# A change to a kernel

A Trainium2 kernel in raw Bass. Each change is traced through the code before it is run; then its result is given, and at the end why.

## The inputs

From the reference program:

~~~python
kernel_name = 'mk_decoder_postln_d4_seqx_r8_5c126a'
~~~

The reference program's inputs, by name, type and shape:

~~~text
x: float32 [8, 128, 128]
ctx_768: float32 [8, 77, 96]
mask_BxS_bf1: bool [8, 128]
mask_BxS2_bf1: bool [8, 77]
L0_attn_Wq: float32 [128, 128]
L0_attn_Wk: float32 [128, 128]
L0_attn_Wv: float32 [128, 128]
L0_xattn_Wq: float32 [128, 1024]
L0_xattn_Wk: float32 [96, 1024]
L0_xattn_Wv: float32 [96, 1024]
L0_xattn_Wo: float32 [1024, 128]
L0_xattn_bo: float32 [128]
L0_ffn_W1: float32 [128, 512]
L0_ffn_b1: float32 [512]
L0_ffn_A1: float32 [3, 128, 8]
L0_ffn_B1: float32 [3, 8, 512]
L0_ffn_R1: float32 [128, 3]
L0_ffn_W2: float32 [512, 128]
L0_ffn_b2: float32 [128]
L0_ffn_A2: float32 [3, 512, 8]
L0_ffn_B2: float32 [3, 8, 128]
L0_ffn_R2: float32 [512, 3]
L1_attn_qkv_w: float32 [384, 128]
L1_attn_qkv_b: float32 [384]
L1_attn_proj_w: float32 [128, 128]
L1_attn_proj_b: float32 [128]
L1_xattn_Wq: float32 [128, 1024]
L1_xattn_Wk: float32 [96, 1024]
L1_xattn_Wv: float32 [96, 1024]
L1_xattn_Wo: float32 [1024, 128]
L1_xattn_bo: float32 [128]
L1_ffn_clip_x: float32 [1]
L1_ffn_clip_down: float32 [1]
L1_ffn_w_gate: float32 [352, 128]
L1_ffn_w_up: float32 [352, 128]
L1_ffn_w_down: float32 [128, 352]
L2_attn_Wq: float32 [128, 128]
L2_attn_Wk: float32 [128, 128]
L2_attn_Wv: float32 [256, 128]
L2_attn_Wg: float32 [256, 128]
L2_attn_Wo: float32 [128, 256]
L2_attn_g_norm_w: float32 [64]
L2_xattn_Wq: float32 [128, 128]
L2_xattn_Wk: float32 [96, 128]
L2_xattn_Wv: float32 [96, 128]
L2_xattn_W_film_in: float32 [128, 256]
L2_xattn_b_film_in: float32 [256]
L2_xattn_W_film_out: float32 [128, 256]
L2_xattn_b_film_out: float32 [256]
L2_xattn_g_norm_in: float32 [128]
L2_xattn_b_norm_in: float32 [128]
L2_xattn_g_norm_out: float32 [128]
L2_xattn_b_norm_out: float32 [128]
L2_xattn_g_ffn: float32 [128]
L2_xattn_b_ffn: float32 [128]
L2_xattn_W1: float32 [128, 512]
L2_xattn_b1: float32 [512]
L2_xattn_W2: float32 [512, 128]
L2_xattn_b2: float32 [128]
L2_xattn_log_dt: float32 [128]
L2_xattn_A_re: float32 [128, 64]
L2_xattn_A_im: float32 [128, 64]
L2_xattn_C_re: float32 [128, 64]
L2_xattn_C_im: float32 [128, 64]
L2_xattn_D_skip: float32 [128]
L2_xattn_mod_gate: float32 []
L2_ffn_Wg: float32 [16, 128]
L2_ffn_We_gate: float32 [16, 64, 128]
L2_ffn_We_up: float32 [16, 64, 128]
L2_ffn_We_down: float32 [16, 128, 64]
L2_ffn_Ws_gate: float32 [256, 128]
L2_ffn_Ws_up: float32 [256, 128]
L2_ffn_Ws_down: float32 [128, 256]
L2_ffn_Wsg: float32 [1, 128]
L3_attn_wq: float32 [128, 128]
L3_attn_wk: float32 [128, 128]
L3_attn_wv: float32 [128, 128]
L3_attn_wo: float32 [128, 128]
L3_xattn_Wq: float32 [128, 512]
L3_xattn_Wk: float32 [96, 512]
L3_xattn_Wv: float32 [96, 512]
L3_xattn_Wo: float32 [512, 128]
L3_xattn_bo: float32 [128]
L3_ffn_W_r: float32 [128, 128]
L3_ffn_W_k: float32 [128, 128]
L3_ffn_W_v: float32 [128, 128]
L3_ffn_mu_r: float32 [128]
L3_ffn_mu_k: float32 [128]
~~~

## The kernel

This version passes the check below. Parts that the changes do not touch are left out, as marked.

~~~python
from contextlib import ExitStack
import concourse.bass as bass
from concourse import mybir
F32 = mybir.dt.float32
ALU = mybir.AluOpType
ACT = mybir.ActivationFunctionType
AX = mybir.AxisListType.X
B, S, D = 8, 128, 128
SK, DC = 77, 96
SLOTS = range(4)
HALVES = B // len(SLOTS)
GH = 8
# ... lines 13 to 15 left out
QMAX = 127.0
ROUND = 12582912.0
TWO_PI = 6.283185307179586
TWO_PI_HI = 6.28125
# ... lines 20 to 26 stand in the diff
    "l0f_ar1": (128, 27), "l0f_w1": (128, 512), "l0f_b1": (25, 512),
    "l0f_ar2": (128, 108), "l0f_w2": (128, 512), "l0f_b2": (25, 128),
    "l1a_w": (128, 384), "l1a_wp": (128, 128), "l1a_block": (128, 128),
    "l1x_wq": (128, 1024), "l1x_wk": (96, 1024), "l1x_wv": (96, 1024), "l1x_wo": (128, 1024),
# ... lines 31 to 33 left out
LATE = {
# ... lines 35 to 46 left out
    "ones_row": (1, 128), "cols": (128, 24), "heads": (128, 4), "l1f_downT": (128, 384),
# ... lines 48 to 69 left out
def st_norm(p):
    return f"pe:{p}cent act:{p}sq pe:{p}var act:{p}lnv act:{p}rstd dve:{p}x".split()
def st_l0a():
    return """pe:l0a.proj act:l0a.qkv pe:l0a.logits dve:l0a.max act:l0a.exp dve:l0a.rsum dve:l0a.probs
        pe:l0a.probsT act:l0a.probsTc pe:l0a.av dve:l0a.y""".split()
def st_cross(p, heads):
    steps = []
    for g in range(heads // GH):
        q = f"{p}.{g}."
        steps += f"""pe:{q}q act:{q}qc pe:{q}k dve:{q}kc act:{q}kca pe:{q}v act:{q}vc pe:{q}scores dve:{q}max dve:{q}sub
            act:{q}exp dve:{q}sum dve:{q}rsum pool:{q}norm pe:{q}probsT act:{q}probsTa dve:{q}probsTb pe:{q}av
            act:{q}out""".split()
    return steps + [f"pe:{p}.wo", f"dve:{p}.y"]
def st_mole():
# ... lines 84 to 90 stand in the diff
def st_flow():
    return """pe:l1a.qkv act:l1a.expqk act:l1a.lnqk act:l1a.qk dve:l1a.sumse dve:l1a.mix act:l1a.vc
        pe:l1a.in_out dve:l1a.recip dve:l1a.qr dve:l1a.kr dve:l1a.sums2e dve:l1a.mix2 pe:l1a.conserved
        dve:l1a.clip act:l1a.expsink dve:l1a.clip2 dve:l1a.srcmax act:l1a.expsrc act:l1a.lnsink act:l1a.sink
        dve:l1a.srcr dve:l1a.vcomp pe:l1a.kvT act:l1a.kvTc pe:l1a.kv dve:l1a.kvm pe:l1a.av
        dve:l1a.o pe:l1a.proj dve:l1a.y""".split()
def st_ffn_up():
    return """dve:l1f.q1 dve:l1f.q2 dve:l1f.q3 pe:l1f.gu act:l1f.silu dve:l1f.h dve:l1f.hmax""".split()
def st_ffn_down():
    return "dve:l1f.r1 dve:l1f.r2 dve:l1f.r3 pe:l1f.down dve:l1f.y".split()
def st_ret():
    return """pe:l2a.qk pe:l2a.vg dve:l2a.cos dve:l2a.sin act:l2a.vgc pool:l2a.rot pool:l2a.qheads act:l2a.expg act:l2a.lng act:l2a.sig
        pe:l2a.scores dve:l2a.decayed pool:l2a.gn pool:l2a.gw pe:l2a.o act:l2a.sq dve:l2a.ms act:l2a.lnms act:l2a.rms
# ... lines 104 to 121 stand in the diff
def st_l3a():
    return """pe:l3a.proj act:l3a.v dve:l3a.cos dve:l3a.sin pool:l3a.rot pe:l3a.logits dve:l3a.max dve:l3a.nmax
        act:l3a.exp dve:l3a.rsum dve:l3a.probs pe:l3a.probsT act:l3a.probsTc pe:l3a.av act:l3a.out pe:l3a.wo
        dve:l3a.y""".split()
def st_mixffn():
    return """dve:l3f.shift dve:l3f.mix pe:l3f.rk act:l3f.expr dve:l3f.relu act:l3f.ka act:l3f.lnr act:l3f.r
        pe:l3f.wv dve:l3f.o dve:l3f.y""".split()
def st_store():
    return ["pe:out.T", "act:out.c", "sp:out.stored"]
class Events:
    def __init__(self, sems, skew, *sublayers):
        self.sems, self.skew, self.where, self.ranks = sems, skew, {}, {}
        self.total = {}
        for step in sum(sublayers, []):
            eng, n = step.split(":")
# ... lines 137 to 140 left out
        self.last = {}
    def rank(self, name):
        return self.ranks[name]
    def value(self, eng, n, s):
        return (n + s // 4 * self.total[eng]) * (16 if eng == "sp" else 1)
    def after(self, name, s):
        eng, n = self.where[name]
        return self.sems[eng][s % 4], self.value(eng, n, s)
    def done(self, name, s):
        eng, n = self.where[name]
        assert self.last.get((eng, s), 0) == n - 1, f"{name} is out of order"
        self.last[eng, s] = n
        return self.sems[eng][s % 4], 16 if eng == "sp" else 1
# ... lines 154 to 169 left out
class Memory:
    def __init__(self, nc, ctx):
# ... lines 172 to 184 left out
        self.carried = sb("carried", [128, B, 384])
        self.work = sb("work", [128, 4, 3280])
        self.y = HALVES * [sb(f"y{s}", [128, S]) for s in SLOTS]
        self.sq = HALVES * [sb(f"sq{s}", [128, S]) for s in SLOTS]
        self.rstd = HALVES * [sb(f"rstd{s}", [128, S]) for s in SLOTS]
# ... lines 190 to 198 left out
        self.ps = HALVES * [ctx.enter_context(nc.psum_tensor(f"ps{s}", [128, 2, 512], F32)) for s in SLOTS]
    def col(self, name):
        return self.w["cols"][:, COL[name]:COL[name] + 1]
def build(nc, dram, out, taps_dram, y_dram):
    with ExitStack() as ctx:
        M = Memory(nc, ctx)
        W = M.w
        mm, tr = nc.tensor.matmul, nc.tensor.transpose
        V = nc.vector
        G = nc.gpsimd
# ... lines 209 to 225 left out
        def A(s):
            return M.ps[s][:, 0, :]
        def Bk(s):
            return M.ps[s][:, 1, :]
        def wk(s, a, n, rows=128):
            return M.work[0:rows, s % 4, a:a + n]
        def sm(s, a, n, rows=128):
            return M.small[s][0:rows, a:a + n]
        def bc(ap, shape):
            return ap.broadcast_to(shape)
        def r3(ap, a):
            return ap.rearrange("p (a b) -> p a b", a=a)
        table = {"exp_ln": False}
        def act_fn(out, src, func, **kw):
            if func in (ACT.Silu, ACT.Gelu, ACT.Sin):
                table["exp_ln"] = False
            elif func in (ACT.Exp, ACT.Ln) and not table["exp_ln"]:
                nc.scalar.preload_act_table_set("natural_log_exp_and_others")
                table["exp_ln"] = True
            return nc.scalar.activation(out, src, func, **kw)
        def norm_pe(pe, E, s, p, y):
            yield E.rank(p + "cent")
            pe.wait_ge(*E.after(y, s))
            mm(A(s)[:, 0:128], W["center"], M.y[s][:, :], start=True, stop=True).then_inc(*E.done(p + "cent", s))
            yield E.rank(p + "var")
            pe.wait_ge(*E.after(p + "sq", s))
            mm(A(s)[:, 128:256], W["mean"], M.sq[s][:, :], start=True, stop=True).then_inc(*E.done(p + "var", s))
        def norm_act(act, E, s, p):
            yield E.rank(p + "sq")
            act.wait_ge(*E.after(p + "cent", s))
            act_fn(M.sq[s][:, :], A(s)[:, 0:128], ACT.Square).then_inc(*E.done(p + "sq", s))
            yield E.rank(p + "lnv")
            act.wait_ge(*E.after(p + "var", s))
            act_fn(M.rstd[s][:, :], A(s)[:, 128:256], ACT.Ln, bias=M.eps[:, 0:1]).then_inc(*E.done(p + "lnv", s))
            yield E.rank(p + "rstd")
            act.wait_ge(*E.after(p + "lnv", s))
            act_fn(M.rstd[s][:, :], M.rstd[s][:, :], ACT.Exp, scale=-0.5).then_inc(*E.done(p + "rstd", s))
        def norm_dve(dve, E, s, p):
            yield E.rank(p + "x")
            dve.wait_ge(*E.after(p + "rstd", s))
            V.tensor_tensor(M.x[s][:, :], A(s)[:, 0:128], M.rstd[s][:, :], ALU.mult).then_inc(*E.done(p + "x", s))
# ... lines 267 to 320 left out
        def cross_pe(pe, E, s, p, heads, x):
            if s == 0:
                pe.wait_ge(loaded[p], count[p])
            for g in range(heads // GH):
# ... lines 325 to 343 left out
                pe.wait_ge(*E.after(q + "qc", s))
# ... lines 345 to 347 left out
                pe.wait_ge(*E.after(q + "kc", s))
# ... lines 349 to 351 left out
                pe.wait_ge(*E.after(q + "vc", s))
# ... lines 353 to 355 left out
                last.then_inc(*E.done(q + "scores", s))
# ... lines 357 to 371 left out
            pe.wait_ge(*E.after(f"{p}.{heads // GH - 1}.out", s))
# ... lines 373 to 377 left out
        def cross_act(act, E, s, p, heads):
            for g in range(heads // GH):
# ... lines 380 to 382 left out
                act_fn(wk(s, 0, 512), A(s), ACT.Copy).then_inc(*E.done(q + "qc", s))
                yield E.rank(q + "kca")
                act.wait_ge(*E.after(q + "k", s))
                act_fn(k_pairs(s)[DH:, :, 1, :], r3(Bk(s)[DH:, 0:4 * SK], 4), ACT.Copy).then_inc(*E.done(q + "kca", s))
                yield E.rank(q + "vc")
                act.wait_ge(*E.after(q + "v", s))
                act_fn(wk(s, 512, 512, SK), A(s)[0:SK, :], ACT.Copy).then_inc(*E.done(q + "vc", s))
                yield E.rank(q + "exp")
                act.wait_ge(*E.after(q + "sub", s))
                act_fn(wk(s, 1024, GH * SK), wk(s, 1024, GH * SK), ACT.Exp, scale=DH ** -0.5)\
                    .then_inc(*E.done(q + "exp", s))
                yield E.rank(q + "probsTa")
                act.wait_ge(*E.after(q + "probsT", s))
                act_fn(wk(s, 0, 512, SK), A(s)[0:SK, :], ACT.Copy).then_inc(*E.done(q + "probsTa", s))
                yield E.rank(q + "out")
                act.wait_ge(*E.after(q + "av", s))
                act_fn(wk(s, 1640 + g * 512, 512), A(s), ACT.Copy).then_inc(*E.done(q + "out", s))
        def cross_dve(dve, E, s, p, heads):
            for g in range(heads // GH):
                q = f"{p}.{g}."
                scores = M.ps[s][:, :, 0:4 * SK].rearrange("p a (h k) -> p a h k", h=4)
# ... lines 404 to 406 left out
                V.tensor_copy(k_pairs(s)[0:DH, :, 0, :], r3(Bk(s)[0:DH, 0:4 * SK], 4)).then_inc(*E.done(q + "kc", s))
                yield E.rank(q + "max")
                dve.wait_ge(*E.after(q + "scores", s))
                V.tensor_reduce(r3(sm(s, 0, GH), 2), scores, AX, ALU.max).then_inc(*E.done(q + "max", s))
# ... lines 411 to 416 left out
                dve.wait_ge(*E.after(q + "exp", s))
                V.tensor_reduce(sm(s, 8, GH), r3(probs, GH), AX, ALU.add).then_inc(*E.done(q + "sum", s))
                yield E.rank(q + "rsum")
                dve.wait_ge(*E.after(q + "sum", s))
                V.reciprocal(sm(s, 16, GH), sm(s, 8, GH)).then_inc(*E.done(q + "rsum", s))
# ... lines 422 to 428 left out
        def cross_pool(pool, E, s, p, heads):
            for g in range(heads // GH):
                q = f"{p}.{g}."
                yield E.rank(q + "norm")
                pool.wait_ge(*E.after(q + "rsum", s))
# ... lines 434 to 436 left out
        def mole_pe(pe, E, s, x):
            if s == 0:
                pe.wait_ge(loaded["l0f"], count["l0f"])
            for k, chunks, at in (("1", 1, 0), ("2", 4, 128)):
                q = f"l0f.{k}."
                gz = A(s)[:, 0:27] if k == "1" else Bk(s)[:, 128:155]
# ... lines 443 to 447 left out
                last.then_inc(*E.done(q + "gz", s))
                yield E.rank(q + "zT")
                pe.wait_ge(*E.after(q + "zg", s))
                tr(Bk(s)[0:25, 256:384], wk(s, 0, 25), ident).then_inc(*E.done(q + "zT", s))
                yield E.rank(q + "base")
                pe.wait_ge(*E.after(q + "zTc", s))
# ... lines 454 to 465 left out
        def mole_act(act, E, s):
            for k in "12":
                q = f"l0f.{k}."
                yield E.rank(q + "exp")
                gz = A(s)[:, 0:27] if k == "1" else Bk(s)[:, 128:155]
                act.wait_ge(*E.after(q + "max", s))
                act_fn(sm(s, 4, 3), gz[:, 24:27], ACT.Exp, bias=sm(s, 0, 1), accum_out=sm(s, 1, 1))\
# ... lines 473 to 479 stand in the diff
                    act_fn(wk(s, 160, 512), A(s), ACT.Relu).then_inc(*E.done(q + "relu", s))
        def mole_dve(dve, E, s, x):
            for k in "12":
                q = f"l0f.{k}."
# ... lines 484 to 504 stand in the diff
        def flow_pe(pe, E, s, x):
            if s == 0:
                pe.wait_ge(loaded["l1a"], count["l1a"])
# ... lines 508 to 533 left out
        def flow_act(act, E, s):
# ... lines 535 to 545 left out
            act_fn(wk(s, 128, 128), wk(s, 128, 128), ACT.Exp, scale=-1.0, accum_out=sm(s, 1, 1))\
                .then_inc(*E.done("l1a.qk", s))
            yield E.rank("l1a.vc")
            act_fn(wk(s, 256, 128), A(s)[:, 256:384], ACT.Identity, bias=M.col("l1a_bv")).then_inc(*E.done("l1a.vc", s))
# ... lines 550 to 562 left out
            act_fn(wk(s, 1024, 128), wk(s, 1024, 128), ACT.Exp, scale=-1.0).then_inc(*E.done("l1a.sink", s))
            yield E.rank("l1a.kvTc")
            act.wait_ge(*E.after("l1a.kvT", s))
            act_fn(wk(s, 1152, 256), A(s)[:, 0:256], ACT.Copy).then_inc(*E.done("l1a.kvTc", s))
        def flow_dve(dve, E, s, x):
            yield E.rank("l1a.sumse")
            dve.wait_ge(*E.after("l1a.qk", s))
# ... lines 570 to 580 left out
            V.scalar_tensor_tensor(wk(s, 640, 128), wk(s, 0, 128), 1.0, wk(s, 640, 128), ALU.mult, ALU.mult,
                                   accum_out=sm(s, 4, 1)).then_inc(*E.done("l1a.qr", s))
            yield E.rank("l1a.kr")
            V.scalar_tensor_tensor(wk(s, 768, 128), wk(s, 128, 128), 1.0, wk(s, 768, 128), ALU.mult, ALU.mult,
                                   accum_out=sm(s, 5, 1)).then_inc(*E.done("l1a.kr", s))
# ... lines 586 to 602 left out
            V.tensor_reduce(sm(s, 8, 1), wk(s, 896, 128), AX, ALU.max, negate=True).then_inc(*E.done("l1a.srcmax", s))
# ... lines 604 to 608 left out
            dve.wait_ge(*E.after("l1a.vc", s))
# ... lines 610 to 635 left out
        def ffn_up_dve(dve, E, s):
# ... lines 637 to 649 left out
            V.tensor_tensor(M.carried[:, s, :], wk(s, 128, 384), Bk(s)[:, 0:384], ALU.mult).then_inc(*E.done("l1f.h", s))
# ... lines 651 to 661 left out
        def ffn_down_dve(dve, E, s):
# ... lines 663 to 671 left out
            V.tensor_scalar(wk(s, 0, 384), wk(s, 0, 384), -QMAX - 1.0, M.maxima[:, 18:19], ALU.max, ALU.mult)\
                .then_inc(*E.done("l1f.r3", s))
# ... lines 674 to 676 left out
        def ret_pe(pe, E, s, x):
# ... lines 678 to 684 left out
            last.then_inc(*E.done("l2a.qk", s))
# ... lines 686 to 689 left out
            mm(A(s), wk(s, 640, 128), wk(s, 2560, 512), start=True, stop=True).then_inc(*E.done("l2a.scores", s))
# ... lines 691 to 706 left out
        def ret_act(act, E, s):
            yield E.rank("l2a.vgc")
            act.wait_ge(*E.after("l2a.vg", s))
            act_fn(wk(s, 768, 512), Bk(s), ACT.Copy).then_inc(*E.done("l2a.vgc", s))
            yield E.rank("l2a.expg")
            act.wait_ge(*E.after("l2a.vgc", s))
            act_fn(wk(s, 2048, 256), wk(s, 1024, 256), ACT.Exp, scale=-1.0).then_inc(*E.done("l2a.expg", s))
# ... lines 714 to 718 left out
            act_fn(wk(s, 2048, 256), wk(s, 2048, 256), ACT.Exp, scale=-1.0).then_inc(*E.done("l2a.sig", s))
            yield E.rank("l2a.sq")
            act.wait_ge(*E.after("l2a.o", s))
            act_fn(wk(s, 1792, 256), Bk(s)[:, 0:256], ACT.Square).then_inc(*E.done("l2a.sq", s))
            yield E.rank("l2a.lnms")
            act.wait_ge(*E.after("l2a.ms", s))
            act_fn(sm(s, 4, 4), sm(s, 0, 4), ACT.Ln, scale=1.0 / 64, bias=M.eps[:, 0:1]).then_inc(*E.done("l2a.lnms", s))
            yield E.rank("l2a.rms")
            act.wait_ge(*E.after("l2a.lnms", s))
            act_fn(sm(s, 8, 4), sm(s, 4, 4), ACT.Exp, scale=-0.5).then_inc(*E.done("l2a.rms", s))
            yield E.rank("l2a.ogTc")
            act.wait_ge(*E.after("l2a.ogT", s))
            act_fn(wk(s, 2560, 256), A(s)[:, 0:256], ACT.Copy).then_inc(*E.done("l2a.ogTc", s))
        def rotate_dve(dve, E, s, p, qk, tab):
            yield E.rank(p + "cos")
            a = A(s).rearrange("p (j w n) -> p j w n", j=2, w=2)
            dve.wait_ge(*E.after(qk, s))
# ... lines 736 to 742 left out
        def rotate_pool(pool, E, s, p):
            yield E.rank(p + "rot")
            pool.wait_ge(*E.after(p + "sin", s))
            G.tensor_tensor(wk(s, 512, 256), wk(s, 0, 256), wk(s, 256, 256), ALU.add).then_inc(*E.done(p + "rot", s))
        def ret_dve(dve, E, s, x):
# ... lines 748 to 751 left out
            dve.wait_ge(*E.after("l2a.scores", s))
            V.tensor_tensor(wk(s, 1280, 512), A(s), W["l2a_decay"], ALU.mult).then_inc(*E.done("l2a.decayed", s))
            yield E.rank("l2a.ms")
            dve.wait_ge(*E.after("l2a.sq", s))
            V.tensor_reduce(sm(s, 0, 4), r3(wk(s, 1792, 256), 4), AX, ALU.add).then_inc(*E.done("l2a.ms", s))
# ... lines 757 to 768 left out
        def ret_pool(pool, E, s):
# ... lines 770 to 780 left out
            G.tensor_tensor(wk(s, 1024, 256), wk(s, 1024, 256), W["l2a_gn"], ALU.mult).then_inc(*E.done("l2a.gn", s))
# ... lines 782 to 784 left out
            G.tensor_tensor(wk(s, 2048, 256), wk(s, 2048, 256), wk(s, 1024, 256), ALU.mult).then_inc(*E.done("l2a.gw", s))
        def film_pe(pe, E, s, x):
# ... lines 787 to 791 left out
            mm(A(s)[:, 128:128 + SK], W["l2x_wk"], M.ctx[s][:, :], start=True, stop=True).then_inc(*E.done("l2x.qk", s))
# ... lines 793 to 795 left out
            pe.wait_ge(*E.after("l2x.qc", s))
            pe.wait_ge(*E.after("l2x.kc", s))
            mm(A(s)[:, 0:4 * SK], wk(s, 0, 128), wk(s, 2409, 4 * SK), start=True, stop=True)\
                .then_inc(*E.done("l2x.scores", s))
# ... lines 800 to 804 left out
            pe.wait_ge(*E.after("l2x.vc", s))
            mm(Bk(s)[:, 256:384], wk(s, 205, 128, SK), wk(s, 1385, 128, SK), start=True, stop=True)\
                .then_inc(*E.done("l2x.ct", s))
            yield E.rank("l2x.film")
# ... lines 809 to 813 left out
            last.then_inc(*E.done("l2x.film", s))
            yield E.rank("l2x.cent")
            mm(Bk(s)[:, 0:128], W["center"], M.x[s][:, :], start=True, stop=True).then_inc(*E.done("l2x.cent", s))
            yield E.rank("l2x.var")
            pe.wait_ge(*E.after("l2x.sq", s))
            mm(Bk(s)[:, 128:256], W["mean"], M.sq[s][:, :], start=True, stop=True).then_inc(*E.done("l2x.var", s))
            yield E.rank("l2x.uT")
            pe.wait_ge(*E.after("l2x.mod", s))
            tr(A(s)[:, 0:128], wk(s, 2409, 128), ident).then_inc(*E.done("l2x.uT", s))
        def film_act(act, E, s):
# ... lines 824 to 829 stand in the diff
                last = act_fn(wk(s, 1000 + h * SK, SK), wk(s, 384 + h * SK, SK), ACT.Exp, bias=sm(s, 40 + h, 1))
            last.then_inc(*E.done("l2x.exp", s))
            yield E.rank("l2x.meanTc")
            act.wait_ge(*E.after("l2x.meanT", s))
            act_fn(wk(s, 1385, 128, SK), Bk(s)[0:SK, 128:256], ACT.Copy).then_inc(*E.done("l2x.meanTc", s))
            yield E.rank("l2x.ctc")
            act.wait_ge(*E.after("l2x.ct", s))
            act_fn(wk(s, 1513, 128), Bk(s)[:, 256:384], ACT.Copy).then_inc(*E.done("l2x.ctc", s))
            yield E.rank("l2x.filmc")
            act.wait_ge(*E.after("l2x.film", s))
            act_fn(wk(s, 1641, 256), A(s)[:, 0:256], ACT.Copy, scale=M.col("gate"))
            act_fn(M.carried[:, s, 128:384], A(s)[:, 256:512], ACT.Copy, scale=M.col("gate"))\
                .then_inc(*E.done("l2x.filmc", s))
            yield E.rank("l2x.sq")
            act.wait_ge(*E.after("l2x.cent", s))
            act_fn(M.sq[s][:, :], Bk(s)[:, 0:128], ACT.Square).then_inc(*E.done("l2x.sq", s))
            yield E.rank("l2x.lnv")
            act.wait_ge(*E.after("l2x.var", s))
            act_fn(M.rstd[s][:, :], Bk(s)[:, 128:256], ACT.Ln, bias=M.eps[:, 0:1]).then_inc(*E.done("l2x.lnv", s))
# ... lines 849 to 868 stand in the diff
            V.scalar_tensor_tensor(r3(wk(s, 384, 4 * SK), 4), r3(A(s)[:, 0:4 * SK], 4), 32 ** -0.5,
                                   bc(mask, [128, 4, SK]), ALU.mult, ALU.add).then_inc(*E.done("l2x.scaled", s))
            for r in range(TOP_K // 8):
                yield E.rank(f"l2x.top{r}")
                dve.wait_ge(*E.after("l2x.work" if r == 0 else f"l2x.cut{r - 1}", s))
                for h in range(4):
                    last = V.max(sm(s, 8 * h if r == 0 else 32 + 16 + 8 * (h % 4), 8), wk(s, 692 + h * SK, SK))
                last.then_inc(*E.done(f"l2x.top{r}", s))
                yield E.rank(f"l2x.cut{r}")
                dve.wait_ge(*E.after(f"l2x.top{r}", s))
                for h in range(4):
                    left = wk(s, 692 + h * SK, SK)
                    last = V.match_replace(left, sm(s, 8 * h if r == 0 else 32 + 16 + 8 * (h % 4), 8), left, NEG)
                last.then_inc(*E.done(f"l2x.cut{r}", s))
            yield E.rank("l2x.nmax")
            V.tensor_scalar(sm(s, 40, 4), sm(s, 0, 32).rearrange("p (h k) -> p h k", k=8)[:, :, 0], -1.0, None, ALU.mult)\
                .then_inc(*E.done("l2x.nmax", s))
# ... lines 886 to 898 stand in the diff
            V.tensor_scalar(sm(s, 88, 4), sm(s, 84, 4), 0.25, W["l2x_tmaskf"][:, s:s + 1],
                            ALU.mult, ALU.mult).then_inc(*E.done("l2x.rmean", s))
            yield E.rank("l2x.mean")
            dve.wait_ge(*E.after("l2x.probs", s))
            V.tensor_reduce(wk(s, 1308, SK), wk(s, 1000, 4 * SK).rearrange("p (h k) -> p k h", h=4), AX, ALU.add)\
                .then_inc(*E.done("l2x.mean", s))
# ... lines 905 to 922 stand in the diff
            pool.wait_ge(*E.after("l2x.scaled", s))
            G.tensor_copy(wk(s, 692, 4 * SK), wk(s, 384, 4 * SK)).then_inc(*E.done("l2x.work", s))
            yield E.rank("l2x.probs")
            pool.wait_ge(*E.after("l2x.rmean", s))
# ... lines 927 to 932 stand in the diff
            pe.wait_ge(*E.after("l2y.h", s))
            for j in range(4):
                c = slice(j * 128, j * 128 + 128)
                mm(Bk(s)[:, c], W["l2x_w1"][:, c], wk(s, 640, 128), start=True, stop=False)
                last = mm(Bk(s)[:, c], W["l2x_b1"][:, c], W["ones_row"], start=False, stop=True)
            last.then_inc(*E.done("l2y.w1", s))
            yield E.rank("l2y.w2")
            pe.wait_ge(*E.after("l2y.gelu", s))
# ... lines 941 to 943 left out
            last.then_inc(*E.done("l2y.w2", s))
            yield from norm_pe(pe, E, s, "l2ym.", "l2y.t")
        def film_out_act(act, E, s):
            yield from norm_act(act, E, s, "l2yn.")
            yield E.rank("l2y.gelu")
            act.wait_ge(*E.after("l2y.w1", s))
            act_fn(wk(s, 768, 512), Bk(s), ACT.Gelu).then_inc(*E.done("l2y.gelu", s))
            yield from norm_act(act, E, s, "l2ym.")
        def film_out_dve(dve, E, s):
            yield E.rank("l2y.modm")
            V.scalar_tensor_tensor(wk(s, 384, 128), M.carried[:, s, 128:256], 1.0, M.carried[:, s, 0:128],
                                   ALU.add, ALU.mult)\
                .then_inc(*E.done("l2y.modm", s))
            yield E.rank("l2y.mod")
            dve.wait_ge(*E.after("l2y.modm", s))
            V.tensor_tensor(wk(s, 384, 128), wk(s, 384, 128), M.carried[:, s, 256:384], ALU.add)\
                .then_inc(*E.done("l2y.mod", s))
            yield E.rank("l2y.xt")
            dve.wait_ge(*E.after("l2y.mod", s))
            V.tensor_tensor(M.y[s][:, :], wk(s, 384, 128), M.x[s][:, :], ALU.add).then_inc(*E.done("l2y.xt", s))
            yield E.rank("l2yn.x")
            dve.wait_ge(*E.after("l2yn.rstd", s))
            V.tensor_tensor(wk(s, 512, 128), A(s)[:, 0:128], M.rstd[s][:, :], ALU.mult).then_inc(*E.done("l2yn.x", s))
            yield E.rank("l2y.h")
            dve.wait_ge(*E.after("l2yn.x", s))
            V.tensor_scalar(wk(s, 640, 128), wk(s, 512, 128), M.col("g_ffn"), M.col("b_ffn"), ALU.mult, ALU.add)\
                .then_inc(*E.done("l2y.h", s))
            yield E.rank("l2y.t")
            dve.wait_ge(*E.after("l2y.w2", s))
            V.scalar_tensor_tensor(M.y[s][:, :], A(s)[:, 0:128], M.col("b2"), M.y[s][:, :], ALU.add, ALU.add)\
                .then_inc(*E.done("l2y.t", s))
# ... lines 975 to 987 stand in the diff
            yield E.rank("l2f.route")
            pe.wait_ge(*E.after(x, s))
            mm(A(s)[:, 0:17], M.x[s][:, :], W["l2f_wr"], start=True, stop=True).then_inc(*E.done("l2f.route", s))
            yield E.rank("l2f.gT")
            pe.wait_ge(*E.after("l2f.gates", s))
            tr(Bk(s)[0:17, 0:128], sm(s, 44, 17), ident).then_inc(*E.done("l2f.gT", s))
            for g in range(5):
                yield E.rank(f"l2f.gu{g}")
                pe.wait_ge(*E.after(f"l2f.hw{g - 1}" if g else "l2f.gTc", s))
# ... lines 997 to 1009 left out
        def moe_act(act, E, s):
            yield E.rank("l2f.exp")
            act.wait_ge(*E.after("l2f.nmax", s))
            act_fn(sm(s, 0, 16), A(s)[:, 0:16], ACT.Exp, bias=sm(s, 80, 1)).then_inc(*E.done("l2f.exp", s))
            yield E.rank("l2f.expw")
            act_fn(sm(s, 60, 1), A(s)[:, 16:17], ACT.Exp, scale=-1.0).then_inc(*E.done("l2f.expw", s))
            yield E.rank("l2f.gTc")
            act.wait_ge(*E.after("l2f.gT", s))
            act_fn(wk(s, 0, 128, 17), Bk(s)[0:17, 0:128], ACT.Copy).then_inc(*E.done("l2f.gTc", s))
# ... lines 1019 to 1022 left out
        def moe_dve(dve, E, s, x):
            yield E.rank("l2f.nmax")
# ... lines 1025 to 1028 left out
            V.tensor_reduce(sm(s, 80, 1), A(s)[:, 0:16], AX, ALU.max, negate=True).then_inc(*E.done("l2f.nmax", s))
# ... lines 1030 to 1035 left out
            yield E.rank("l2f.top")
            dve.wait_ge(*E.after("l2f.exp", s))
            V.max(sm(s, 61, 8), sm(s, 0, 16)).then_inc(*E.done("l2f.top", s))
            yield E.rank("l2f.two")
            dve.wait_ge(*E.after("l2f.top", s))
            V.tensor_copy(sm(s, 69, 2), sm(s, 61, 2)).then_inc(*E.done("l2f.two", s))
            yield E.rank("l2f.cut")
            dve.wait_ge(*E.after("l2f.two", s))
# ... lines 1044 to 1056 stand in the diff
            V.tensor_scalar(sm(s, 44, 16), sm(s, 44, 16), sm(s, 82, 1), None, ALU.mult).then_inc(*E.done("l2f.gates", s))
            for g in range(5):
                yield E.rank(f"l2f.u{g}")
                dve.wait_ge(*E.after(f"l2f.silu{g}", s))
# ... lines 1061 to 1092 left out
        def l3a_act(act, E, s):
            yield E.rank("l3a.v")
            act.wait_ge(*E.after("l3a.proj", s))
            act_fn(wk(s, 768, 128), Bk(s)[:, 0:128], ACT.Copy).then_inc(*E.done("l3a.v", s))
            yield E.rank("l3a.exp")
            act.wait_ge(*E.after("l3a.nmax", s))
            act_fn(wk(s, 896, 128), Bk(s)[:, 128:256], ACT.Exp, bias=sm(s, 1, 1), scale=D ** -0.5,
                   accum_out=sm(s, 2, 1)).then_inc(*E.done("l3a.exp", s))
            yield E.rank("l3a.probsTc")
            act.wait_ge(*E.after("l3a.probsT", s))
            act_fn(wk(s, 1024, 128), Bk(s)[:, 256:384], ACT.Copy).then_inc(*E.done("l3a.probsTc", s))
            yield E.rank("l3a.out")
            act.wait_ge(*E.after("l3a.av", s))
            act_fn(wk(s, 1152, 128), Bk(s)[:, 384:512], ACT.Copy).then_inc(*E.done("l3a.out", s))
        def l3a_dve(dve, E, s, x):
# ... lines 1108 to 1112 left out
            V.tensor_reduce(sm(s, 0, 1), Bk(s)[:, 128:256], AX, ALU.max).then_inc(*E.done("l3a.max", s))
            yield E.rank("l3a.nmax")
            dve.wait_ge(*E.after("l3a.max", s))
            V.tensor_scalar(sm(s, 1, 1), sm(s, 0, 1), -D ** -0.5, None, ALU.mult).then_inc(*E.done("l3a.nmax", s))
            yield E.rank("l3a.rsum")
            dve.wait_ge(*E.after("l3a.exp", s))
            V.reciprocal(sm(s, 3, 1), sm(s, 2, 1)).then_inc(*E.done("l3a.rsum", s))
            yield E.rank("l3a.probs")
            dve.wait_ge(*E.after("l3a.rsum", s))
# ... lines 1122 to 1138 left out
        def mixffn_act(act, E, s):
            yield E.rank("l3f.expr")
            act.wait_ge(*E.after("l3f.rk", s))
            act_fn(wk(s, 512, 128), A(s)[:, 0:128], ACT.Exp, scale=-1.0).then_inc(*E.done("l3f.expr", s))
# ... lines 1143 to 1150 left out
            act_fn(wk(s, 512, 128), wk(s, 512, 128), ACT.Exp, scale=-1.0).then_inc(*E.done("l3f.r", s))
# ... lines 1152 to 1177 left out
        def store_act(act, E, s):
            yield E.rank("out.c")
            act.wait_ge(*E.after("out.T", s))
            act_fn(M.sq[s][:, :], A(s)[:, 256:384], ACT.Copy).then_inc(*E.done("out.c", s))
        def store_sp(sp, E, s):
            yield E.rank("out.stored")
            sp.wait_ge(*E.after("out.c", s))
            sp.dma_start(out[s, :, :], M.sq[s][:, :])\
# ... lines 1186 to 1188 left out
        low = sum(c for n, (_, c) in LATE.items() if n.startswith(("l2a", "l2x")))
        T = M.late[:, low:low + sum(LATE[n][1] for g in LOAD_LAST for n in LOAD_ORDER[LOAD_NAMES.index(g)])]
        zpow = T[:, 0:2048].rearrange("p (b c n) -> p b c n", b=16, c=2)
        upow = T[:, 2048:3072].rearrange("p (a c n) -> p a c n", a=8, c=2)
        prod = [T[:, 3072 + 2048 * k:5120 + 2048 * k].rearrange("p (b m) -> p b m", b=16) for k in range(2)]
        q_raw = T[:, 7168:8320]
        T = M.carried[:, :, :].rearrange("p a b -> p (a b)")
# ... lines 1196 to 1202 stand in the diff
            n, clock, pace = [0], [-5.0], [0.5]
            def link(ins):
                n[0] += 1
# ... lines 1206 to 1294 left out
            scale = tmp[:, 30, 0:8]
# ... lines 1296 to 1312 left out
        def prep_act_steps(act):
            yield -5
            act.wait_ge(loaded["l0a"], count["l0a"])
            act_fn(tmp[:, 39, 0:1], M.col("log_dt"), ACT.Exp).then_inc(prep_act, 1)
# ... lines 1317 to 1321 left out
        def prep_pool_steps(pool):
            for a in range(8):
# ... lines 1324 to 1328 left out
                G.tensor_tensor(prod[a % 2], zpow[:, :, :, :].rearrange("p b c n -> p b (c n)"),
                                bc(u, [128, 16, 128]), ALU.mult).then_inc(prep_pool, 1)
# ... lines 1331 to 1333 left out
        E = Events(sems, SKEW["A"],
# ... lines 1335 to 1448 left out
        E = Events(sems, SKEW["B"], st_ffn_up())
# ... lines 1450 to 1473 left out
        E = Events(sems, SKEW["C"], st_ffn_down(), st_norm("n1f."), st_ret(), st_norm("n2a."),
# ... lines 1475 to 1512 left out
        with nc.Block() as block:
# ... lines 1514 to 1535 left out
            def _(sp):
                sp.wait_ge(dve_step, 4)
                sp.wait_ge(act_step, 4)
                for g in range(4):
                    sp.dma_start(y_dram[:, 32 * g:32 * g + 32, :].rearrange("b d t -> b (d t)"),
                                 y_rows[32 * g:32 * g + B, :]).then_inc(y_stored, 16)
                sp.wait_ge(y_stored, 16 * 4)
                sp.dma_start(M.carried[:, :, 0:S], y_dram.rearrange("b d t -> d b t")).then_inc(y_back, 16)
                sp.wait_ge(y_back, 16)
        nc.all_engine_barrier(sems_to_clear=cleared)
        E = Events(sems, SKEW["E"],
            st_film_out(), st_norm("n2x."), st_moe(), st_norm("n2f."), st_l3a(),
            st_norm("n3a."), st_cross("l3x", 8), st_norm("n3x."), st_mixffn(), st_norm("n3f."), st_store())
        with nc.Block() as block:
# ... lines 1550 to 1591 left out
                    yield from mixffn_dve(dve, E, s, "n3x.x")
                    yield from norm_dve(dve, E, s, "n3f.")
                E.staggered(dve, program)
            @block.gpsimd
# ... lines 1596 to 1601 stand in the diff
            @block.sync
            def _(sp):
                def program(s):
                    yield from store_sp(sp, E, s)
                E.staggered(sp, program)
        nc.all_engine_barrier(sems_to_clear=cleared)
def constants(np):
    f = np.float32
    eye = np.eye(128, dtype=f)
    c = {"ident": eye, "center": eye - f(1 / 128), "mean": np.full((128, 128), 1 / 128, f),
         "ones_row": np.ones((1, 128), f), "heads": np.kron(np.eye(4, dtype=f), np.ones((32, 1), f)),
# ... lines 1613 to 1619 left out
    decay = np.where(diff[:, None, :] >= 0, np.exp(rate[None, :, None] * np.maximum(diff, 0)[:, None, :]), 0.0)
# ... lines 1621 to 1625 left out
    sel = np.zeros((17, 10, 128), f)
# ... lines 1627 to 1632 left out
def lay_out(np, a):
# ... lines 1634 to 1676 left out
    col = {"l0x_bo": "L0_xattn_bo", "l1x_bo": "L1_xattn_bo", "l3x_bo": "L3_xattn_bo", "l1a_bp": "L1_attn_proj_b",
# ... lines 1678 to 1703 left out
~~~

## The check

Each version is built for the chip and then run in the instruction-level simulator with its race detector on. The run must end, and the outputs must be finite and agree with the reference within bounds. A version can fail by a data race, a semaphore race, a deadlock, NaN or inf, wrong values, a read of memory that it has not written, or a refusal by the build. The simulator fills memory that was never written with NaN and refuses most reads of bytes that still belong to an earlier tile.

## Change 1, to the kernel above

~~~diff
--- before.py
+++ after.py
@@ -20,7 +20,7 @@
 PI = 3.1415925
 NEG = -3.0e38
 TOP_K = 32
-SKEW = {"A": (0, 3, 6, 9), "B": (0, 1, 2, 3), "C": (0, 6, 12, 18), "E": (0, 3, 6, 9)}
+SKEW = {"A": (0, 5, 8, 12), "B": (0, 1, 2, 4), "C": (0, 5, 10, 15), "E": (0, 3, 5, 8)}
 EARLY = {
     "l0a_w": (128, 384),
     "l0x_wq": (128, 1024), "l0x_wk": (96, 1024), "l0x_wv": (96, 1024), "l0x_wo": (128, 1024),
@@ -84,7 +84,7 @@
     steps = []
     for k in "12":
         q = f"l0f.{k}."
-        steps += f"""pe:{q}gz dve:{q}max act:{q}exp dve:{q}rsum dve:{q}gates dve:{q}zg pe:{q}zT act:{q}zTc
+        steps += f"""pe:{q}gz dve:{q}max act:{q}exp dve:{q}rsum dve:{q}zg pe:{q}zT act:{q}zTc
             pe:{q}base""".split()
         steps += [f"act:{q}relu"] if k == "1" else []
     return steps + ["dve:l0f.y"]
@@ -104,18 +104,18 @@
         dve:l2a.on dve:l2a.og pe:l2a.ogT act:l2a.ogTc pe:l2a.wo dve:l2a.y""".split()
 def st_film():
     top = [f"dve:l2x.{n}{r}" for r in range(TOP_K // 8) for n in ("top", "cut")]
-    return ["pe:l2x.qk", "pe:l2x.v", "act:l2x.qc", "dve:l2x.kc", "pe:l2x.scores", "dve:l2x.vc", "dve:l2x.scaled",
-            "pool:l2x.work", *top, *"""dve:l2x.nmax act:l2x.exp dve:l2x.picked dve:l2x.sum
+    return ["pe:l2x.qk", "pe:l2x.v", "act:l2x.qc", "act:l2x.kc", "pe:l2x.scores", "act:l2x.vc", "dve:l2x.scaled",
+            "pool:l2x.work", *top, *"""dve:l2x.nmax act:l2x.exp dve:l2x.picked
             dve:l2x.rsum dve:l2x.rmean pool:l2x.probs dve:l2x.mean pe:l2x.meanT act:l2x.meanTc pe:l2x.ct act:l2x.ctc
-            pe:l2x.film act:l2x.filmc pe:l2x.cent act:l2x.sq pe:l2x.var act:l2x.lnv act:l2x.rstd
-            dve:l2x.x1 dve:l2x.modm dve:l2x.mod0 dve:l2x.mod pe:l2x.uT act:l2x.usave""".split()]
+            pe:l2x.film act:l2x.filmc pool:l2x.fg pool:l2x.fb0 pool:l2x.fb pe:l2x.cent act:l2x.sq pe:l2x.var act:l2x.lnv act:l2x.rstd
+            dve:l2x.x1 dve:l2x.mod0 dve:l2x.mod pe:l2x.uT act:l2x.usave""".split()]
 def st_film_out():
-    return """dve:l2y.modm dve:l2y.mod dve:l2y.xt""".split() + st_norm("l2yn.") \
+    return """pool:l2y.xb dve:l2y.modm dve:l2y.mod dve:l2y.xt""".split() + st_norm("l2yn.") \
         + "dve:l2y.h pe:l2y.w1 act:l2y.gelu pe:l2y.w2 dve:l2y.t".split() + st_norm("l2ym.") \
-        + ["dve:l2y.xg", "dve:l2y.y"]
+        + ["dve:l2y.y"]
 def st_moe():
     steps = """pe:l2f.route dve:l2f.nmax act:l2f.exp act:l2f.expw dve:l2f.w1 dve:l2f.w dve:l2f.top dve:l2f.two
-        dve:l2f.cut dve:l2f.sel dve:l2f.sum dve:l2f.rsum dve:l2f.gates pe:l2f.gT act:l2f.gTc""".split()
+        dve:l2f.cut dve:l2f.sel dve:l2f.rsum dve:l2f.gates pe:l2f.gT act:l2f.gTc""".split()
     for g in range(5):
         steps += [f"pe:l2f.gu{g}", f"act:l2f.silu{g}", f"dve:l2f.u{g}", f"dve:l2f.hw{g}"]
     return steps + ["pe:l2f.down", "dve:l2f.y"]
@@ -473,7 +473,7 @@
                     .then_inc(*E.done(q + "exp", s))
                 yield E.rank(q + "zTc")
                 act.wait_ge(*E.after(q + "zT", s))
-                act_fn(wk(s, 32, 128, 25), Bk(s)[0:25, 256:384], ACT.Copy).then_inc(*E.done(q + "zTc", s))
+                act_fn(wk(s, 32, 128, 25), Bk(s)[0:25, 256:384], ACT.Copy, scale=1.0 / 8).then_inc(*E.done(q + "zTc", s))
                 if k == "1":
                     yield E.rank(q + "relu")
                     act.wait_ge(*E.after(q + "base", s))
@@ -484,21 +484,17 @@
                 yield E.rank(q + "max")
                 gz = A(s)[:, 0:27] if k == "1" else Bk(s)[:, 128:155]
                 dve.wait_ge(*E.after(q + "gz", s))
-                V.memset(wk(s, 24, 1), 1.0)
+                V.memset(wk(s, 24, 1), 8.0)
                 V.tensor_reduce(sm(s, 0, 1), gz[:, 24:27], AX, ALU.max, negate=True).then_inc(*E.done(q + "max", s))
                 yield E.rank(q + "rsum")
                 dve.wait_ge(*E.after(q + "exp", s))
                 V.reciprocal(sm(s, 2, 1), sm(s, 1, 1)).then_inc(*E.done(q + "rsum", s))
-                yield E.rank(q + "gates")
-                dve.wait_ge(*E.after(q + "rsum", s))
-                V.tensor_scalar(sm(s, 8, 3), sm(s, 4, 3), sm(s, 2, 1), 1.0 / 8, ALU.mult, ALU.mult)\
-                    .then_inc(*E.done(q + "gates", s))
                 yield E.rank(q + "zg")
                 gz = A(s)[:, 0:27] if k == "1" else Bk(s)[:, 128:155]
-                dve.wait_ge(*E.after(q + "gates", s))
-                V.tensor_tensor(r3(wk(s, 0, 24), 3), r3(gz[:, 0:24], 3),
-                                bc(sm(s, 8, 3).rearrange("p (e r) -> p e r", r=1), [128, 3, 8]), ALU.mult)\
-                    .then_inc(*E.done(q + "zg", s))
+                dve.wait_ge(*E.after(q + "rsum", s))
+                V.scalar_tensor_tensor(r3(wk(s, 0, 24), 3), r3(gz[:, 0:24], 3), sm(s, 2, 1),
+                                       bc(sm(s, 4, 3).rearrange("p (e r) -> p e r", r=1), [128, 3, 8]), ALU.mult,
+                                       ALU.mult).then_inc(*E.done(q + "zg", s))
             yield E.rank("l0f.y")
             dve.wait_ge(*E.after("l0f.2.base", s))
             V.tensor_tensor(M.y[s][:, :], A(s)[:, 0:128], M.x[s][:, :], ALU.add).then_inc(*E.done("l0f.y", s))
@@ -824,6 +820,13 @@
             yield E.rank("l2x.qc")
             act.wait_ge(*E.after("l2x.qk", s))
             act_fn(wk(s, 0, 128), A(s)[:, 0:128], ACT.Copy).then_inc(*E.done("l2x.qc", s))
+            yield E.rank("l2x.kc")
+            for h in range(4):
+                last = act_fn(wk(s, 2409 + h * SK, SK), A(s)[:, 128:128 + SK], ACT.Copy, scale=W["heads"][:, h:h + 1])
+            last.then_inc(*E.done("l2x.kc", s))
+            yield E.rank("l2x.vc")
+            act.wait_ge(*E.after("l2x.v", s))
+            act_fn(wk(s, 205, 128, SK), Bk(s)[0:SK, 0:128], ACT.Copy).then_inc(*E.done("l2x.vc", s))
             yield E.rank("l2x.exp")
             act.wait_ge(*E.after("l2x.nmax", s))
             for h in range(4):
@@ -849,20 +852,7 @@
             yield E.rank("l2x.rstd")
             act.wait_ge(*E.after("l2x.lnv", s))
             act_fn(M.rstd[s][:, :], M.rstd[s][:, :], ACT.Exp, scale=-0.5).then_inc(*E.done("l2x.rstd", s))
-            yield E.rank("l2x.usave")
-            act.wait_ge(*E.after("l2x.uT", s))
-            act_fn(M.carried[:, s, 0:128], A(s)[:, 0:128], ACT.Copy)\
-                .then_inc(*E.done("l2x.usave", s))
         def film_dve(dve, E, s):
-            yield E.rank("l2x.kc")
-            dve.wait_ge(*E.after("l2x.qk", s))
-            dve.wait_ge(*E.after("l2x.qc", s))
-            V.tensor_tensor(r3(wk(s, 2409, 4 * SK), 4), bc(r3(A(s)[:, 128:128 + SK], 1), [128, 4, SK]),
-                            bc(W["heads"].rearrange("p (h k) -> p h k", k=1), [128, 4, SK]), ALU.mult)\
-                .then_inc(*E.done("l2x.kc", s))
-            yield E.rank("l2x.vc")
-            dve.wait_ge(*E.after("l2x.v", s))
-            V.tensor_copy(wk(s, 205, 128, SK), Bk(s)[0:SK, 0:128]).then_inc(*E.done("l2x.vc", s))
             yield E.rank("l2x.scaled")
             dve.wait_ge(*E.after("l2x.scores", s))
             mask = W["l2x_maskf"].rearrange("p (b k) -> p b k", b=B)[:, s:s + 1, :]
@@ -886,13 +876,13 @@
             yield E.rank("l2x.picked")
             dve.wait_ge(*E.after("l2x.exp", s))
             dve.wait_ge(*E.after(f"l2x.cut{TOP_K // 8 - 1}", s))
-            V.scalar_tensor_tensor(wk(s, 1000, 4 * SK), wk(s, 692, 4 * SK), NEG * 0.5, wk(s, 1000, 4 * SK),
-                                   ALU.is_lt, ALU.mult).then_inc(*E.done("l2x.picked", s))
-            yield E.rank("l2x.sum")
+            for h in range(4):
+                e = wk(s, 1000 + h * SK, SK)
+                last = V.scalar_tensor_tensor(e, wk(s, 692 + h * SK, SK), NEG * 0.5, e, ALU.is_lt, ALU.mult,
+                                              accum_out=sm(s, 80 + h, 1))
+            last.then_inc(*E.done("l2x.picked", s))
+            yield E.rank("l2x.rsum")
             dve.wait_ge(*E.after("l2x.picked", s))
-            V.tensor_reduce(sm(s, 80, 4), r3(wk(s, 1000, 4 * SK), 4), AX, ALU.add).then_inc(*E.done("l2x.sum", s))
-            yield E.rank("l2x.rsum")
-            dve.wait_ge(*E.after("l2x.sum", s))
             V.reciprocal(sm(s, 84, 4), sm(s, 80, 4)).then_inc(*E.done("l2x.rsum", s))
             yield E.rank("l2x.rmean")
             dve.wait_ge(*E.after("l2x.rsum", s))
@@ -905,18 +895,14 @@
             yield E.rank("l2x.x1")
             dve.wait_ge(*E.after("l2x.rstd", s))
             V.tensor_tensor(wk(s, 2153, 128), Bk(s)[:, 0:128], M.rstd[s][:, :], ALU.mult).then_inc(*E.done("l2x.x1", s))
-            yield E.rank("l2x.modm")
+            yield E.rank("l2x.mod0")
             dve.wait_ge(*E.after("l2x.x1", s))
-            V.tensor_scalar(wk(s, 2153, 128), wk(s, 2153, 128), M.col("g_in"), M.col("b_in"), ALU.mult, ALU.add)\
-                .then_inc(*E.done("l2x.modm", s))
-            yield E.rank("l2x.mod0")
-            dve.wait_ge(*E.after("l2x.modm", s))
-            dve.wait_ge(*E.after("l2x.filmc", s))
-            V.scalar_tensor_tensor(wk(s, 2281, 128), wk(s, 1641, 128), 1.0, wk(s, 2153, 128), ALU.add, ALU.mult)\
-                .then_inc(*E.done("l2x.mod0", s))
+            dve.wait_ge(*E.after("l2x.fg", s))
+            V.tensor_tensor(wk(s, 2153, 128), wk(s, 2153, 128), wk(s, 2281, 128), ALU.mult).then_inc(*E.done("l2x.mod0", s))
             yield E.rank("l2x.mod")
             dve.wait_ge(*E.after("l2x.mod0", s))
-            V.tensor_tensor(wk(s, 2409, 128)[:, ::-1], wk(s, 2281, 128), wk(s, 1769, 128), ALU.add)\
+            dve.wait_ge(*E.after("l2x.fb", s))
+            V.tensor_tensor(wk(s, 2409, 128)[:, ::-1], wk(s, 2153, 128), wk(s, 1769, 128), ALU.add)\
                 .then_inc(*E.done("l2x.mod", s))
         def film_pool(pool, E, s):
             yield E.rank("l2x.work")
@@ -927,6 +913,17 @@
             G.tensor_tensor(r3(wk(s, 1000, 4 * SK), 4), r3(wk(s, 1000, 4 * SK), 4),
                             bc(sm(s, 88, 4).rearrange("p (h k) -> p h k", k=1), [128, 4, SK]), ALU.mult)\
                 .then_inc(*E.done("l2x.probs", s))
+            yield E.rank("l2x.fg")
+            pool.wait_ge(*E.after("l2x.filmc", s))
+            G.tensor_scalar(wk(s, 2281, 128), wk(s, 1641, 128), 1.0, M.col("g_in"), ALU.add, ALU.mult)\
+                .then_inc(*E.done("l2x.fg", s))
+            yield E.rank("l2x.fb0")
+            G.tensor_scalar(wk(s, 1641, 128), wk(s, 1641, 128), 1.0, M.col("b_in"), ALU.add, ALU.mult)\
+                .then_inc(*E.done("l2x.fb0", s))
+            yield E.rank("l2x.fb")
+            pool.wait_ge(*E.after("l2x.fb0", s))
+            G.tensor_tensor(wk(s, 1769, 128), wk(s, 1769, 128), wk(s, 1641, 128), ALU.add)\
+                .then_inc(*E.done("l2x.fb", s))
         def film_out_pe(pe, E, s):
             yield from norm_pe(pe, E, s, "l2yn.", "l2y.xt")
             yield E.rank("l2y.w1")
@@ -975,13 +972,14 @@
             yield E.rank("l2ym.x")
             dve.wait_ge(*E.after("l2ym.rstd", s))
             V.tensor_tensor(wk(s, 512, 128), A(s)[:, 0:128], M.rstd[s][:, :], ALU.mult).then_inc(*E.done("l2ym.x", s))
-            yield E.rank("l2y.xg")
+            yield E.rank("l2y.y")
             dve.wait_ge(*E.after("l2ym.x", s))
-            V.tensor_scalar(wk(s, 512, 128), wk(s, 512, 128), M.col("g_out"), M.col("b_out"), ALU.mult, ALU.add)\
-                .then_inc(*E.done("l2y.xg", s))
-            yield E.rank("l2y.y")
-            dve.wait_ge(*E.after("l2y.xg", s))
-            V.tensor_tensor(M.y[s][:, :], wk(s, 512, 128), M.x[s][:, :], ALU.add).then_inc(*E.done("l2y.y", s))
+            dve.wait_ge(*E.after("l2y.xb", s))
+            V.scalar_tensor_tensor(M.y[s][:, :], wk(s, 512, 128), M.col("g_out"), wk(s, 0, 128), ALU.mult, ALU.add)\
+                .then_inc(*E.done("l2y.y", s))
+        def film_out_pool(pool, E, s):
+            yield E.rank("l2y.xb")
+            G.tensor_scalar(wk(s, 0, 128), M.x[s][:, :], M.col("b_out"), None, ALU.add).then_inc(*E.done("l2y.xb", s))
         def moe_pe(pe, E, s, x):
             if s == 0:
                 pe.wait_ge(loaded["l2f"], count["l2f"])
@@ -1044,13 +1042,11 @@
             V.match_replace(sm(s, 22, 22), sm(s, 69, 8), sm(s, 0, 22), -100.0).then_inc(*E.done("l2f.cut", s))
             yield E.rank("l2f.sel")
             dve.wait_ge(*E.after("l2f.cut", s))
-            V.scalar_tensor_tensor(sm(s, 44, 16), sm(s, 22, 16), -50.0, sm(s, 0, 16), ALU.is_lt, ALU.mult)\
+            V.scalar_tensor_tensor(sm(s, 44, 16), sm(s, 22, 16), -50.0, sm(s, 0, 16), ALU.is_lt, ALU.mult,
+                                   accum_out=sm(s, 81, 1))\
                 .then_inc(*E.done("l2f.sel", s))
-            yield E.rank("l2f.sum")
+            yield E.rank("l2f.rsum")
             dve.wait_ge(*E.after("l2f.sel", s))
-            V.tensor_reduce(sm(s, 81, 1), sm(s, 44, 16), AX, ALU.add).then_inc(*E.done("l2f.sum", s))
-            yield E.rank("l2f.rsum")
-            dve.wait_ge(*E.after("l2f.sum", s))
             V.reciprocal(sm(s, 82, 1), sm(s, 81, 1)).then_inc(*E.done("l2f.rsum", s))
             yield E.rank("l2f.gates")
             dve.wait_ge(*E.after("l2f.rsum", s))
@@ -1196,7 +1192,7 @@
         ssm = T[:, 0:256].rearrange("p (v n) -> p v n", v=4)
         tmp = T[:, 256:256 + 2560].rearrange("p (v n) -> p v n", n=64)
         chain = [sems[e][0] for e in ("dve", "act", "pool", "pe")]
-        START, SUM_PACE = 10, 8
+        START, SUM_PACE = 4, 6
         marks = {}
         stands = []
         def prep_dve_steps(dve):
@@ -1596,6 +1592,7 @@
             def _(pool):
                 zero_k(pool, 2)
                 def program(s):
+                    yield from film_out_pool(pool, E, s)
                     yield from rotate_pool(pool, E, s, "l3a.")
                     yield from cross_pool(pool, E, s, "l3x", 8)
                 E.staggered(pool, program)
~~~

### Trace

1. The diff, in order.
 - `SKEW` and `START, SUM_PACE` change issue order and pacing only.
 - `st_mole` drops `gates`.
 - `st_film` moves `kc` and `vc` from dve to act, drops `sum` and `modm`, and adds pool `fg`, `fb0`, `fb`. It still ends `pe:l2x.uT act:l2x.usave`.
 - `st_film_out` adds `pool:l2y.xb` and drops `xg`. `st_moe` drops `sum`.
 - `mole_act` and `mole_dve`: the copy takes scale 1/8, the memset becomes 8.0, and `zg` is a fused op on `sm` 2 and 4..6.
 - `film_act` gains `kc` (wk 2409..2716) and `vc` (wk 205..332), and loses the `l2x.usave` block.
 - `film_dve` loses `kc` and `vc`, fuses `picked` with accumulators `sm` 80..83, and rewires `mod0` and `mod`.
 - `film_pool` gains three ops on wk 1641, 1769 and 2281.
 - `film_out` fuses `l2y.y` and adds `film_out_pool` writing wk 0..127.
 - `moe_dve` fuses `sel` with accumulator `sm` 81.
 - The gpsimd program of block E calls `film_out_pool` first.

2. Mole gates. Old: `zg = gz * exp * rsum / 8`, with a constant row of 1.0. New: `zg = gz * rsum * exp`, then `zTc` scales all 25 rows by 1/8. The constant row becomes 8.0/8 = 1.0. The wait on `rsum` also covers `exp`, because `rsum` waited on it. One PSUM tensor input and one SBUF tensor input are legal on VectorE. Values agree.

3. `kc` on ScalarE. It reads `A(s)[:, 128:205]`, written by the group ending in `l2x.qk`, and the preceding `qc` waits for `l2x.qk` on the same engine. Each head is scaled by the per-partition column `W["heads"][:, h:h + 1]`, which gives the same product as before. Four writes cover 2409 to 2717, and the last carries the increment. ScalarE is a strict FIFO. PE reads them after `pe.wait_ge(*E.after("l2x.kc", s))`, and `E.after` now resolves to the act semaphore since `where` comes from the step list. `vc` waits for `l2x.v`, and PE waits for `vc`. Both close.

4. `picked`. For each head, `(left < NEG/2) * e` with `accum_out` replaces the reduce over 77 columns. Does the accumulator sum? `l1a.qr` uses the same `mult` form with `accum_out` as its row sum, and add is what the removed reduce did. `rsum` waits on `picked`, whose increment sits on the fourth op. The columns 80..83 match those read.

5. Film algebra. Old: `(1+g)*(x1*g_in+b_in)+beta`. New: `fg=(1+g)*g_in`, `fb0=(1+g)*b_in`, `fb=beta+fb0`, `mod=x1*fg+fb`. These are equal. `fb0` overwrites 1641..1768 right after `fg` reads them on Pool, with no wait between the two; on the chip each core reads and writes its own partitions and works through its instructions in order, so there the overwrite likely stays behind the read. `fb` waits on `fb0`. `mod0` waits on `x1` and `fg`; `mod` waits on `mod0` and `fb`. The other waits are complete.

6. The removed save. Before, `film_act` ended with a wait on `l2x.uT`, a copy of `A(s)[:, 0:128]` to `M.carried[:, s, 0:128]`, and `.then_inc(*E.done("l2x.usave", s))`. Does another changed function now do it? `film_dve` ends at `l2x.mod`, `film_pool` at `l2x.fb`, and `film_pe` at `l2x.uT`. None does. A second emitter in an untouched line would have failed the assert in `done` in the passing version, since the step would have been counted twice. So the step is listed and never issued.

7. Effect on counting. `total["act"]` is built from the step lists, so in phase C it still counts `usave`. Call it T. `value` returns `n + s // 4 * T`, on semaphore `sems["act"][s % 4]`. For s=0 all waits use n ≤ T-1 and are met. When the s=0 program ends, the act semaphore of slot 0 holds T-1, not T. The assert in `done` is keyed by `(eng, s)`, so the first act step for s=4 compares 0 with 0 and does not notice. Whether the unseen lines of `staggered` check totals cannot be told.

8. First trip of the second half, s=4. In phase C the first act step is `n1f.sq`, n=1, because `st_ffn_down` has no act step. Its increment takes the semaphore from T-1 to T. `norm_pe` then issues `pe.wait_ge(*E.after(p + "sq", s))`, a wait for 1 + T. The next act increment would come from `n1f.lnv`, which does `act.wait_ge(*E.after(p + "var", s))`, and `var` sits behind that PE wait. PE waits for act and act waits for PE. Act work of s=5, 6 or 7 increments other semaphores and cannot help, and those slots are short by one too.

9. Does phase C cover s=4..7? `HALVES` is 2, `carried` has B=8 rows, `value` uses `s // 4`, and the later y exchange handles all eight rows. Yes. Waits in the second half are stricter than the increments supply, so none passes early and no race precedes the stop. Any unseen waiter on `l2x.usave` in the first half would need the missing count as well.

10. The data side. `M.carried[:, s, 0:128]` would also lack the transposed u, leaving stale values for the SSM part. That lies after the hang.

11. `l2y.xb` in phase E has no wait of its own. For s=4 it writes wk 0..127 of slot 0, while s=0 may still use that range (`probsTa` writes wk 0..511 after Pool's last step `norm`). Whether `staggered` orders this is unseen. It is a possible race, but a later phase. The fused `l2y.y` waits for both `l2ym.x` and `l2y.xb`. `l2f.sel` writes `sm` 81 and `rsum` waits on it.

12. Ranking. The missing `usave` increment stops phase C at the first PE wait on an act step of s=4, on every schedule. The possibly unordered `l2y.xb` and the stale `carried` bytes come later. The forecast is a deadlock.

Verdict before the run: it deadlocks (chance of passing: 3 in 100).

### Result

The version deadlocked.

~~~text
DeadlockException: Deadlock detected!
simulate(): machine quiescent with 5 timeline(s) still parked — deadlock:
  Core 0: ACT waits for an instruction of its own.
  Core 0: ACT is stuck at I-5413 (EventSemaphore, just before kernel.py:245): act_done0 (Sem127) is 24 and must be >= 25. ACT I-5414 (Activation, kernel.py:245) would add 1, but comes 1 instruction after this wait, on the same engine; 117 more instructions would add to it.
  Core 0: DVE is stuck at I-5981 (EventSemaphore, just before kernel.py:660): act_done0 (Sem127) is 24 and must be >= 25. ACT I-5414 (Activation, kernel.py:245) would add 1, but comes 1 instruction after I-5413, where ACT is stuck; 117 more instructions would add to it.
  Core 0: PL is stuck at I-6453 (EventSemaphore, just before kernel.py:742): act_done0 (Sem127) is 24 and must be >= 25. ACT I-5414 (Activation, kernel.py:245) would add 1, but comes 1 instruction after I-5413, where ACT is stuck; 117 more instructions would add to it.
  Core 0: SP is stuck at I-6552 (EventSemaphore): barrier_Pool_Activation_PE_DVE_SP_release (Sem97) is 0 and must be >= 1. PL I-6555 (EventSemaphore, just before kernel.py:1506) would add 4, but comes 54 instructions after I-6453, where PL is stuck; 5 more instructions would add to it.
  Core 0: PE is stuck at I-4943 (EventSemaphore, just before kernel.py:656): act_done0 (Sem127) is 24 and must be >= 25. ACT I-5414 (Activation, kernel.py:245) would add 1, but comes 1 instruction after I-5413, where ACT is stuck; 117 more instructions would add to it.
~~~

## Trying a fix

Steps 6 and 7 found it: phase C lists 25 act steps, film_act issues 24, so act_done0 stays at 24. All five parked timelines follow; the >= 25 waits, likely in staggered, stop slot 0's reuse earlier than step 8 forecast. Restoring the usave copy supplies both increment and data.

~~~diff
--- before.py
+++ after.py
@@ -853,4 +853,7 @@
             act.wait_ge(*E.after("l2x.lnv", s))
             act_fn(M.rstd[s][:, :], M.rstd[s][:, :], ACT.Exp, scale=-0.5).then_inc(*E.done("l2x.rstd", s))
+            yield E.rank("l2x.usave")
+            act.wait_ge(*E.after("l2x.uT", s))
+            act_fn(M.carried[:, s, 0:128], A(s)[:, 0:128], ACT.Copy).then_inc(*E.done("l2x.usave", s))
         def film_dve(dve, E, s):
             yield E.rank("l2x.scaled")
~~~

The restored copy issues the 25th act step after uT, so act_done0 reaches 25 and carried receives the transposed u before later phases read it. No memory is added. The remaining risk is phase E, not reached before: l2y.xb has no wait of its own and writes wk 0..127, but slot reuse is likely ordered by staggered, as Pool's parked wait suggests. The fused film and routing operations agree algebraically. Chance of passing: 90 in 100.

The patched version passed the check.

The pass confirms that restoring the copy and its increment lets phase C finish, and that phase E, which the failing run never reached, passes too; the patched version was not run on a chip. The patch cures the fault and gives up nothing that the change set out to do. "Phase C lists 25 act steps" rests on a partly left-out constructor; the messages print the threshold of 25. "film_act issues 24" is false: `film_act` issues 10 of its 11 listed steps, and 24 is what ACT issues for slot 0 in its first trip through phase C.

## Why change 1 failed

The rule comes from the code, where `total` and `value` are built from the step lists: a threshold computed from a list needs every listed step that it counts issued exactly once. Before the change, the block at the end of `film_act` kept list and increments equal. A chip would hang too, since no instruction that can run raises the semaphore; the Trainium skill's page on debugging hangs names unsatisfiable waits as a cause.

The trace in hindsight. Steps 6 and 7 decided it: a listed step is never issued, and the slot ends one short of T.

Step 8 is false in "Its increment takes the semaphore from T-1 to T", in "The next act increment would come from `n1f.lnv`" and in "PE waits for act and act waits for PE": ACT is parked before the increment of `n1f.sq`, on a wait for its own count, and PE's unmet wait asks for 25, which is T, not 1 + T. Step 12 repeats it with "the first PE wait on an act step of s=4"; four engines stop at one common threshold.

Step 7 left a check in `staggered` open; the message shows waits on ACT's total, likely made there. Step 11 left the ordering of `l2y.xb` open; the patched version keeps that write unchanged and passes with the race detector on, so a handover wait in phase E as well is likely. Step 9 inferred phase coverage from partly hidden lines.

To carry over. When a change adds, moves or deletes step names or bodies in a kernel whose semaphore thresholds are computed from a list of step names, match every listed name to exactly one issued increment on that engine, the last step of each list included.
